# A change to a kernel

A Trainium2 kernel in raw Bass. Each change is traced through the code before it is run; then its result is given, and at the end why.

## The inputs

From the reference program:

~~~python
kernel_name = 'mk_seq_preln_d1_jaxref_r4_64e654'
~~~

The reference program's inputs, by name, type and shape:

~~~text
L0_attn_X: float32 [8, 2048, 256]
L0_attn_W_Q: float32 [256, 256]
L0_attn_W_K: float32 [256, 256]
L0_attn_W_V: float32 [256, 256]
L0_ffn_w_gate: float32 [704, 256]
L0_ffn_w_up: float32 [704, 256]
L0_ffn_w_down: float32 [256, 704]
~~~

## The kernel

This version passes the check below. Parts that the changes do not touch are left out, as marked.

~~~python
from contextlib import ExitStack
import numpy as np
import concourse.bass as bass
from concourse import mybir
F32 = mybir.dt.float32
F32R = mybir.dt.float32r
I32 = mybir.dt.int32
ALU = mybir.AluOpType
ACT = mybir.ActivationFunctionType
AX = mybir.AxisListType
P = 128
B, L, D = 8, 2048, 256
F = 704
KT = D // P
T = L // P
CH = 512
NC = L // CH
CT = CH // P
GAMMA, SCALE_BASE, EPS = 0.9, 512.0, 1e-5
ZERO_FROM = int(np.ceil(np.log(2.0 ** -126) / np.log(GAMMA)))
BAND = max(d for d in range(T) if d * P - (P - 1) < ZERO_FROM)
ND = 2 * BAND + 1
QB = 16
XB, HB = D // QB, F // QB
PIECES = [(0, 256), (256, 256), (512, F - 512)]
HK = -(-F // P)
HCOL = [min(k * P, F - P) for k in range(HK)]
WC = F * D // P
WB = WC // QB
MAGIC = 1.5 * 2.0 ** 22
EXPONENT = 0x7F800000
SIXTH = 1.0 / 6.0
BELOW = 1.0 - 2.0 ** -22
PASSES = ((0, 0), (0, 1), (1, 0))
PRIME = 3
RING = 3
XR = 4
W_SLOTS = 3
def band(t):
    return list(range(max(0, t - BAND), min(T, t + BAND + 1)))
def groups(t):
    bs = band(t)
    size = CT if 0 < t < T - 1 else CT - 1
    first = len(bs) % size or size
    return [bs[:first]] + [bs[i:i + size] for i in range(first, len(bs), size)]
# ... lines 46 to 49 left out
    def step(s, has, weights=False):
# ... lines 51 to 81 left out
def build(nc, X, WQ, WK, WV, WG, WU, WD, rot_tab, decay_tab, eye, out):
    first_plan, loop_plan, end_plan = plan_slots()
    NS0, NS = len(first_plan), len(loop_plan)
    assert NS % RING == 0
    NCH = B * NC
    with ExitStack() as ctx:
        def sb(name, shape, dt=F32):
            return ctx.enter_context(nc.sbuf_tensor(name, shape, dt))
        def sem(name):
# ... lines 91 to 124 stand in the diff
        aggr_pad = sb("aggr_pad", [P, 1])
        minus_half = sb("minus_half", [P, CT])
        smax, nmax = sb("smax", [P, 2]), sb("nmax", [P, 2])
        psum_row = sb("psum_row", [P, 2, 2])
# ... lines 129 to 139 stand in the diff
        pv_out, dn_out = acc[:, 0, :], acc[:, 1, :]
        t_bank = [ring[0], ring[1]]
        v_bank = [ring[2][:, :].rearrange("p (t d) -> p t d", t=2), acc[:, :, :]]
        ident_in, decay_in, wqkv_in = sem("ident_in"), sem("decay_in"), sem("wqkv_in")
        w_loaded = [sem(f"w_{n}_loaded") for n in ("gate", "up", "down")]
# ... lines 145 to 157 stand in the diff
        stored = [sem(f"stored{i}") for i in range(XR)]
        filled, hi_done, freed = sem("filled"), sem("hi_done"), sem("freed")
        scored, maxed, nmax_set, exped, summed, decayed = sem("scored"), sem("maxed"), sem("nmax_set"), sem("exped"), sem("summed"), sem("decayed")
        pv_done, dn_done, x1_done, y_done = sem("pv_done"), sem("dn_done"), sem("x1_done"), sem("y_done")
        ln2_step, ln2_var, ln2_rstd = sem("ln2_step"), sem("ln2_var"), sem("ln2_rstd")
        xq_step, xg_ready, xq_ready = sem("xq_step"), sem("xg_ready"), sem("xq_ready")
        x_levelled, h_levelled = sem("x_levelled"), sem("h_levelled")
        hq_step, hv_ready, hg_ready, hq_ready = sem("hq_step"), sem("hv_ready"), sem("hg_ready"), sem("hq_ready")
# ... lines 166 to 168 left out
        first, last = (0, 0, first_plan), (B - 1, NS0 + (B - 1) * NS, end_plan)
        def has(at, t):
            return t < T and (t >= 0 or at[2] is not first_plan)
        def tile(at, t):
            return at[0] * T + t
        def nth(at, *key):
            return at[1] + at[2][key]
        def bank(at, *key):
            before = 0 if at[2] is first_plan else NS0 if at[2] is loop_plan else NS0 + (B - 1) * NS
            return ring[(before + at[2][key]) % RING]
# ... lines 179 to 181 left out
        def blocks(ap):
            return ap.rearrange("p (b k) -> p b k", k=QB)
        def spread(ap, n):
            return ap.unsqueeze(2).to_broadcast([ap.shape[0], n, QB])
        def w_jobs(i):
            m, j = divmod(i, W_SLOTS)
            src = w_stage[m]
# ... lines 189 to 195 left out
            def to(piece):
                p0, w = PIECES[piece]
                return 2 * p0 + (w if up else 0)
            if j < KT:
                moves = [(r * P, src[:, r * D + j * P:r * D + (j + 1) * P]) for r in range(4)]
                return moves, [(0, P, n * 2 * P, 2 * P, lambda x, n=n: w_gu[x][:, j, to(n):to(n) + 2 * P]) for n in range(2)]
            moves = [(k * P, src[:, 4 * D + k * P:4 * D + (k + 1) * P]) for k in range(KT)] + [(KT * P, src[:, 5 * D:5 * D + P])]
            return moves, [(0, P, 0, 2 * P, lambda x: w_gu[x][:, :, to(2):to(2) + P]), (0, P, 2 * P, P, lambda x: w_gu[x][:, :, to(2) + P:to(2) + P + P // 2])]
        def w_view(ap, dst):
            return ap.rearrange("p (a n) -> p a n", a=dst.shape[1]) if len(dst.shape) == 3 else ap
# ... lines 206 to 212 stand in the diff
                rows = X[bass.ds(b * L + c * CH, CH), :].rearrange("(t p) d -> p t d", p=P)
# ... lines 214 to 223 stand in the diff
                if not keep:
                    sp.wait_ge(v_split, 2 * g + 2 + PRIME)
                    for x in range(2):
                        sp.dma_start(v_dram[to, c, x].rearrange("o p t d -> p (o t) d"), vals[x][:, tiles, :].bitcast(F32)).then_inc(v_out[c], 16)
# ... lines 228 to 265 stand in the diff
                sp.dma_start(x_res[:, t % XR, :], X[bass.ds(j * L + t * P, P), :]).then_inc(res_loaded[t % XR], 16)
            def store(j, t):
                sp.wait_ge(y_done, j * T + t + 1)
                sp.dma_start(out[bass.ds(j * L + t * P, P), :], x_res[:, t % XR, :]).then_inc(stored[t % XR], 16)
            def load_keys(j, c):
                sp.wait_ge(scored, 2 * (j * T + T - 1) + c // 2 + 1)
                for x in range(2):
                    sp.dma_start(keys[x][:, :, c * CH:(c + 1) * CH].bitcast(F32), k_dram[bass.ds(j + 1, 1), c, x].rearrange("o p k n -> p (o k) n")).then_inc(k_back[c], 16)
            def load_values(j, c):
                sp.wait_ge(pv_done, j * T + min(c * CT + CT - 1 + BAND, T - 1) + 1)
                for x in range(2):
                    sp.dma_start(vals[x][:, c * CT:(c + 1) * CT, :].bitcast(F32), v_dram[bass.ds(j + 1, 1), c, x].rearrange("o p t d -> p (o t) d")).then_inc(v_back[c], 16)
            def step(j, s, is_first, more):
# ... lines 279 to 288 stand in the diff
                        load_values(j, c)
                    if user >= T - 1 and s == 0 and not is_first:
                        load_values(j - 1, c)
# ... lines 292 to 305 stand in the diff
                for s in range(T):
                    step(j, s, False, True)
            for s in range(T):
                step(B - 1, s, False, False)
            for t in range(T - XR, T):
                store(B - 1, t)
            for i in range(XR):
                sp.wait_ge(stored[i], B * T // XR * 16)
        @block.tensor
        def _(pe):
# ... lines 316 to 323 left out
            def chunk_x(i, c):
                pe.wait_ge(xn_ready, i * NC + c + 1)
                for k in range(KT):
                    for t in range(CT):
                        mm = pe.transpose(t_bank[k][:, t * P:(t + 1) * P], x_in[c % 2][:, t, k * P:(k + 1) * P], ident[:])
                    mm.then_inc(xt_filled, 1)
            def chunk(i, c, following):
                g, x = i * NC + c, xT[c % 2]
                pe.wait_ge(xt_split, KT * g + KT)
                for o in range(4):
                    if o % 2 == 0:
                        pe.wait_ge(rotated, 2 * (g - 1) + o // 2 + 1 + PRIME)
# ... lines 336 to 341 left out
                for h in range(2):
                    pe.wait_ge(v_split, 2 * (g - 1) + h + 1 + PRIME)
# ... lines 344 to 351 left out
            with pe.Fori(0, B - 1) as i:
                for c in range(NC):
                    chunk(i, c, (i, c + 1) if c + 1 < NC else (i + 1, 0))
            for c in range(NC):
                chunk(B - 1, c, (B - 1, c + 1) if c + 1 < NC else None)
            def slot(at, *key):
                pe.wait_ge(freed, nth(at, *key) - (RING - 1) + PRIME)
                return bank(at, *key)
            def copied(at, *key):
# ... lines 361 to 367 stand in the diff
                    if o % 2 == 0 and (s or at[2] is not first_plan):
                        pe.wait_ge(exped, 2 * g - 1 + o // 2)
                    mm = product(score[:, o, :], lambda a, k: q_st[s % 2][:, a, k, :],
                                 lambda m, k: keys[m][:, k, o * CH:(o + 1) * CH], range(KT))
                    if o % 2:
                        mm.then_inc(scored, 1)
                    if o == 1:
                        attend_begun(at, s - 1)
            def weights(at, i):
                dst = slot(at, "w", i)
                pe.wait_ge(w_quant, i // W_SLOTS + 1)
# ... lines 379 to 398 left out
            def attend(at, t, meanwhile, later):
# ... lines 400 to 406 left out
                for g, bs in enumerate(gs):
# ... lines 408 to 412 left out
                    for kb in bs:
                        if at[2] is not first_plan and kb % CT == 0 and t == max(0, kb - BAND):
                            pe.wait_ge(v_back[kb // CT], batch * 32)
# ... lines 416 to 428 left out
            def h_transposed(at, t):
                if has(at, t):
                    pe.wait_ge(hq_ready, tile(at, t) + 1)
                    for h, ks in enumerate((range(0, CT), range(CT, HK))):
                        dst = slot(at, "hT", t, h)
                        for j, k in enumerate(ks):
                            mm = pe.transpose(dst[:, j * P:(j + 1) * P], hq[t % 2][:, HCOL[k]:HCOL[k] + P], ident[:])
                        mm.then_inc(filled, 1)
            def gate_up(at, t):
                if has(at, t):
                    copied(at, "xqT", t)
                    for p, (p0, w) in enumerate(PIECES):
                        dst = slot(at, "gu", t, p)
                        product(dst[:, 0:2 * w], lambda a, k: xqT[a][:, k, :],
                                lambda m, k: w_gu[m][:, k, 2 * p0:2 * (p0 + w)], range(KT)).then_inc(filled, 1)
# ... lines 444 to 449 stand in the diff
                        pe.wait_ge(x1_done, tile(at, t + 3) + 1)
                    product(dn_out, lambda a, k: hT[a][:, k, :], lambda m, k: w_dn[m][:, k, :],
                            range(HK)).then_inc(dn_done, 1)
# ... lines 453 to 462 left out
            pe.wait_ge(rotated, 2 * NCH + PRIME)
            pe.wait_ge(v_split, 2 * NCH + PRIME)
            for s in range(T):
                step(first, s)
            with pe.Fori(1, B) as j:
                at = later(j)
                for s in range(T):
                    step(at, s)
            for s in range(T, T + 4):
# ... lines 472 to 482 stand in the diff
                    if i < 2:
                        dst = dst.rearrange("p (e i) -> p e i", e=2)
                    act.activation(dst, src, ACT.Copy).then_inc(wqkv_hi, 1)
            def normalised(i, c):
                g, x = i * NC + c, x_in[c % 2]
                act.wait_ge(ln1_rstd, g + 1)
                for t in range(CT):
# ... lines 490 to 492 left out
                for t in range(CT):
                    op = act.activation(x[:, t, :], x[:, t, :], ACT.Copy, scale=rstd1[:, t:t + 1])
                op.then_inc(xn_ready, 1)
            def chunk_x(i, c):
                for k in range(KT):
                    act.wait_ge(xt_filled, KT * (i * NC + c) + k + 1 + PRIME)
                    act.activation(xT[c % 2][0][:, k, :], t_bank[k][:], ACT.Copy).then_inc(xt_hi, 1)
            def chunk_k(i, c):
# ... lines 501 to 513 stand in the diff
                    act.wait_ge(v_filled, 2 * (i * NC + c) + h + 1)
                    act.activation(vals[0][:, c * CT + 2 * h:c * CT + 2 * h + 2, :], v_bank[h], ACT.Copy).then_inc(v_hi, 1)
            def chunk(i, c, following):
                if following:
# ... lines 518 to 524 stand in the diff
            with act.Fori(0, B - 1) as i:
                for c in range(NC):
                    chunk(i, c, (i, c + 1) if c + 1 < NC else (i + 1, 0))
                    normalised(*((i, c + 2) if c + 2 < NC else (i + 1, c + 2 - NC)))
            for c in range(NC):
                chunk(B - 1, c, (B - 1, c + 1) if c + 1 < NC else None)
                if c + 2 < NC:
                    normalised(B - 1, c + 2)
            def upper(dst, src, at, *key):
                act.wait_ge(filled, nth(at, *key) + 1)
                act.activation(dst, src, ACT.Copy).then_inc(hi_done, 1)
            def weights(at, i):
                act.wait_ge(filled, nth(at, "w", i) + 1)
                for p0, p1, col, n, dst in w_jobs(i)[1]:
                    op = act.activation(dst(0), w_view(bank(at, "w", i)[p0:p1, col:col + n], dst(0)), ACT.Copy)
                op.then_inc(hi_done, 1)
# ... lines 541 to 543 left out
            def attend(at, t, gs):
                for g in gs:
                    n = len(groups(t % T)[g]) * P
                    upper(pT[g % 2][:, 0, 0:n], bank(at, "pT", t, g)[:, 0:n], at, "pT", t, g)
            def h_transposed(at, t):
                if has(at, t):
                    for h, n in enumerate((CT, HK - CT)):
                        upper(hT[0][:, h * CT:h * CT + n, :].rearrange("p k t -> p (k t)"),
                              bank(at, "hT", t, h)[:, 0:n * P], at, "hT", t, h)
# ... lines 553 to 559 stand in the diff
                                   score[:, 2 * h:2 * h + 2, :], ACT.Exp, bias=nmax[:, s % 2:s % 2 + 1],
                                   accum_out=psum_row[:, s % 2, h:h + 1]).then_inc(exped, 1)
                act.wait_ge(exped, 2 * g + 2)
                act.activation(rsum[:, s % 2:s % 2 + 1], psum_row[:, s % 2, 0:1], ACT.Identity,
                               bias=psum_row[:, s % 2, 1:2]).then_inc(summed, 1)
# ... lines 565 to 577 stand in the diff
                x_transposed(at, s - 2)
                attend(at, s - 1, range(2, n - 1))
                if n > 2:
                    attend(at, s - 1, range(n - 1, n))
                h_transposed(at, s - 4)
# ... lines 583 to 588 stand in the diff
                at = later(j)
                for s in range(T):
                    step(at, s)
            for s in range(T, T + 4):
                step(last, s)
        @block.gpsimd
# ... lines 595 to 603 stand in the diff
            def add_keys(i, c):
                pool.wait_ge(rotated, 2 * (i * NC + c) + 1 + PRIME)
# ... lines 606 to 620 stand in the diff
                pool.wait_ge(w_levelled, n + 1)
                pool.tensor_tensor(blocks(w_stage[n]), blocks(w_stage[n]), spread(ws[n], WB), ALU.mult).then_inc(w_quant, 1)
            rstd_chunk(0, 0)
            rstd_chunk(0, 1)
            with pool.Fori(0, B - 1) as i:
                for c in range(NC):
# ... lines 627 to 648 stand in the diff
                                       decay[:, off:off + (k1 - k0) * P], ALU.mult).then_inc(decayed, 1)
            def x_quantised(at, t):
                if has(at, t):
                    pool.wait_ge(xg_ready, tile(at, t) + 1)
                    pool.tensor_tensor(xv[:], xv[:], xe[:], ALU.subtract).then_inc(x_levelled, 1)
                    if has(at, t - 1):
                        pool.wait_ge(filled, nth(at, "xqT", t - 1) + 1)
                    pool.wait_ge(x_levelled, tile(at, t) + 1)
                    pool.tensor_tensor(blocks(xq[:]), blocks(xv[:]), spread(xs[:], XB), ALU.mult).then_inc(xq_ready, 1)
# ... lines 658 to 680 stand in the diff
            with pool.Fori(1, B) as j:
                at = later(j)
# ... lines 683 to 687 left out
        def _(dve):
            def chain(done, first):
                n = [0]
                def then(instruction):
                    n[0] += 1
                    instruction.then_inc(done, 1)
                def wait():
                    dve.wait_ge(done, first + n[0])
                return then, wait, lambda: n[0]
            def scales(then, wait, am, s, rs):
                then(dve.tensor_scalar(s, am, SIXTH, 1e-12, ALU.mult, ALU.max))
                wait()
                then(dve.reciprocal(rs, s))
            def levels(then, wait, v, e, last, meanwhile=lambda i: None):
                then(dve.tensor_scalar(e.bitcast(I32), v.bitcast(I32), EXPONENT, None, ALU.bitwise_and))
                meanwhile(1)
                wait()
                then(dve.tensor_scalar(e, e, 1.0, MAGIC, ALU.max, ALU.mult))
                meanwhile(2)
                wait()
# ... lines 708 to 714 stand in the diff
                        hi, lo = (x.rearrange("p (e i) -> p e i", e=2) for x in (hi, lo))
                    dve.wait_ge(wqkv_hi, i * KT + k + 1)
                    dve.tensor_tensor(lo, src, hi.bitcast(F32), ALU.subtract).then_inc(wqkv_lo, 1)
            def normalise(i, c):
                g = i * NC + c
                dve.wait_ge(x_loaded[c % 2], (i * (NC // 2) + c // 2) * 16 + 16)
                for t in range(CT):
                    dve.bn_stats(st1[:, t, :], x_in[c % 2][:, t, :]).then_inc(ln1_stat, 1)
                dve.wait_ge(ln1_stat, g * (2 * CT) + CT)
# ... lines 724 to 726 left out
                dve.wait_ge(ln1_stat, g * (2 * CT) + 2 * CT)
                if c or not isinstance(i, int) or i:
                    dve.wait_ge(xn_ready, g)
                dve.tensor_scalar(nmean1[:], mv1[:, :, 0], -1.0, None, ALU.mult)
                dve.tensor_scalar(var1[:], mv1[:, :, 1], EPS, None, ALU.add).then_inc(ln1_var, 1)
            def chunk_x(i, c):
                for k in range(KT):
                    dve.wait_ge(xt_hi, KT * (i * NC + c) + k + 1)
# ... lines 735 to 743 stand in the diff
                dve.tensor_tensor(buf[:, 2, :], odd, cos, ALU.mult)
                dve.tensor_tensor(buf[:, 3, :], even, sin, ALU.mult).then_inc(rotated, 1)
            def rotate_keys(i, c):
                if c or not isinstance(i, int) or i:
                    dve.wait_ge(k_split, i * NC + c)
# ... lines 749 to 755 stand in the diff
                    tiles = slice(c * CT + 2 * h, c * CT + 2 * h + 2)
                    dve.wait_ge(v_hi, 2 * (i * NC + c) + h + 1)
                    dve.tensor_tensor(vals[1][:, tiles, :], v_bank[h], vals[0][:, tiles, :].bitcast(F32), ALU.subtract).then_inc(v_split, 1)
            def chunk_k(i, c):
                cols = slice(c * CH, (c + 1) * CH)
                dve.wait_ge(k_hi, i * NC + c + 1)
                dve.tensor_tensor(keys[1][:, :, cols], rot_k[:, 0:4:2, :], keys[0][:, :, cols].bitcast(F32),
                                  ALU.subtract).then_inc(k_split, 1)
            def weights(n):
                then, wait, count = chain(w_step, n * NSTEP_W)
                dve.wait_ge(w_loaded[n], 16)
                then(dve.tensor_reduce(wam, blocks(w_stage[n]), AX.X, ALU.max, apply_absolute_value=True))
                wait()
                scales(then, wait, wam, ws[n], wrs)
                wait()
                then(dve.tensor_tensor(blocks(w_stage[n]), blocks(w_stage[n]), spread(wrs, WB), ALU.mult))
                wait()
                if n:
                    dve.wait_ge(w_levelled, n)
# ... lines 775 to 781 stand in the diff
                for c in range(NC):
                    rotate_keys(i, c)
                    rotate_queries(i, c)
                    chunk_x(*((i, c + 1) if c + 1 < NC else (i + 1, 0)))
# ... lines 786 to 799 left out
            def lower(dst, src, hi, at, *key):
                dve.wait_ge(hi_done, nth(at, *key) + 1)
                dve.tensor_tensor(dst, src, hi.bitcast(F32), ALU.subtract).then_inc(freed, 1)
            def weights_lower(at, i):
                dve.wait_ge(hi_done, nth(at, "w", i) + 1)
                for p0, p1, col, n, dst in w_jobs(i)[1]:
                    op = dve.tensor_tensor(dst(1), w_view(bank(at, "w", i)[p0:p1, col:col + n], dst(1)), dst(0).bitcast(F32), ALU.subtract)
                op.then_inc(freed, 1)
            def maxima(at, s, h):
# ... lines 809 to 811 left out
                dve.wait_ge(scored, 2 * g + h + 1)
                dve.tensor_reduce(smax[:, h:h + 1], score[:, 2 * h:2 * h + 2, :], AX.XY, ALU.max).then_inc(maxed, 1)
                if h:
                    dve.wait_ge(maxed, 2 * g + 2)
                    dve.tensor_scalar(nmax[:, s % 2:s % 2 + 1], smax[:, 0:1], smax[:, 1:2], -1.0, ALU.max, ALU.mult).then_inc(nmax_set, 1)
# ... lines 817 to 829 left out
            def residual(at, t):
# ... lines 831 to 833 left out
                then, wait, count = chain(ln2_step, g * NSTEP_LN2)
                dve.wait_ge(summed, g + 1)
                then(dve.reciprocal(rinv[:], rsum[:, t % 2:t % 2 + 1]))
                wait()
                dve.wait_ge(pv_done, g + 1)
                batch = at[0] if t >= 0 else at[0] - 1
                dve.wait_ge(res_loaded[t % XR], (batch * (T // XR) + t % T // XR) * 16 + 16)
                dve.scalar_tensor_tensor(x1, pv_out, rinv[:, 0:1], x1, ALU.mult, ALU.add).then_inc(x1_done, 1)
                dve.wait_ge(x1_done, g + 1)
                then(dve.bn_stats(st2[:], x1))
                wait()
                dve.memset(aggr_pad[:], 0.0)
                then(dve.bn_aggr(mv2[:], st2[:]))
                wait()
                dve.tensor_scalar(var2[:], mv2[:, 1:2], EPS, None, ALU.add).then_inc(ln2_var, 1)
                assert count() == NSTEP_LN2
            def x_scales(at, t, meanwhile):
# ... lines 851 to 855 left out
                then, wait, count = chain(xq_step, g * NSTEP_XQ)
# ... lines 857 to 861 left out
                wait()
                then(dve.tensor_reduce(xam[:], blocks(xv[:]), AX.X, ALU.max, apply_absolute_value=True))
                meanwhile(1)
                wait()
                scales(then, wait, xam[:], xs[:], xrs[:])
                meanwhile(2)
                assert count() == NSTEP_XQ - 3
            def x_levels(at, t, meanwhile):
# ... lines 870 to 873 left out
                then, wait, count = chain(xq_step, (tile(at, t) + 1) * NSTEP_XQ - 3)
                wait()
                then(dve.tensor_tensor(blocks(xv[:]), blocks(xv[:]), spread(xrs[:], XB), ALU.mult))
                meanwhile(0)
                wait()
                levels(then, wait, xv[:], xe[:], xg_ready, meanwhile)
                assert count() == 3
            def h_made(at, t, p):
# ... lines 882 to 908 stand in the diff
                    dve.wait_ge(dn_done, tile(at, t) + 1)
                    dve.tensor_tensor(x_res[:, t % XR, :], dn_out, x_res[:, t % XR, :], ALU.add).then_inc(y_done, 1)
            def step(at, s):
# ... lines 912 to 924 stand in the diff
                result(at, s - 4)
            for s in range(T):
                step(first, s)
            with dve.Fori(1, B) as j:
# ... lines 929 to 933 left out
def rotation_tables():
# ... lines 935 to 941 left out
    sin, cos, down = np.sin(angle), np.cos(angle), f(1.0) / scale
# ... lines 943 to 971 left out
~~~

## The check

Each version is built for the chip and then run in the instruction-level simulator with its race detector on. The run must end, and the outputs must be finite and agree with the reference within bounds. A version can fail by a data race, a semaphore race, a deadlock, NaN or inf, wrong values, a read of memory that it has not written, or a refusal by the build. The simulator fills memory that was never written with NaN and refuses most reads of bytes that still belong to an earlier tile. The race detector takes semaphore waits and drains, with what follows from them, as order. Queue order serves between TensorE's matmuls and transposes, except in the row-tile case below; on another engine it does not order a compute instruction's write after an earlier compute instruction's read, whatever the distance. It also counts as data races, when nothing orders them, two engines on one PSUM bank and 32-partition quadrant, reads included; two matmuls from different row tiles of one tiling mode into one bank and quadrant; and two Pool instructions in which different Q7 cores both read or both write the same 16 partitions, the cores being counted from each operand's start partition. A wait on an engine's compute instruction covers its earlier compute instructions. Most reads of SBUF or PSUM bytes last written under another tensor's name are refused, padding included.

## Change 1, to the kernel above

~~~diff
--- before.py
+++ after.py
@@ -91,34 +91,20 @@
             return ctx.enter_context(nc.semaphore(name))
         k_dram = nc.dram_tensor("k_dram", (B, NC, 2, P, KT, CH), F32, kind="Internal").ap()
         v_dram = nc.dram_tensor("v_dram", (B, NC, 2, P, CT, D), F32, kind="Internal").ap()
-        q_dram = nc.dram_tensor("q_dram", (B, NC, P, CT, 2, KT, P), F32, kind="Internal").ap()
+        q_dram = nc.dram_tensor("q_dram", (B, NC, P, KT, CH), F32, kind="Internal").ap()
         ident = sb("ident", [P, P])
-        decay = sb("decay", [P, ND * P])
-        w_in = [sb(f"w_in{i}", [P, KT, 3 * D], F32R) for i in range(2)]
-        w_gu = [sb(f"w_gu{i}", [P, KT, 2 * F], F32R) for i in range(2)]
-        w_dn = [sb(f"w_dn{i}", [P, HK, D], F32R) for i in range(2)]
         keys = [sb(f"keys{i}", [P, KT, L], F32R) for i in range(2)]
         vals = [sb(f"vals{i}", [P, T, D], F32R) for i in range(2)]
-        q_stage = sb("q_stage", [P, CT, 2, KT, P], F32R)
-        q_st = [sb(f"q_st{i}", [P, 2, KT, P], F32R) for i in range(2)]
-        xT0 = [sb(f"xT{i}", [P, KT, CH], F32R) for i in range(2)]
-        pT = [sb(f"pT{i}", [P, 2, CT * P], F32R) for i in range(2)]
-        xT = [xT0, pT]
-        tab = sb("tab", [P, 4, CH])
-        probs = sb("probs", [P, L])
-        rot_q = probs[:, :].rearrange("p (a n) -> p a n", a=4)
-        rot_k = sb("rot_k", [P, 4, CH])
-        h_buf = sb("h_buf", [P, 2 * F])
-        hv, he = (h_buf[:, i * F:(i + 1) * F] for i in range(2))
+        decay = sb("decay", [P, ND * P])
+        h_buf, hq_buf = [sb(f"h_buf{i}", [P, 2 * F]) for i in range(2)], sb("hq_buf", [P, 2 * F])
+        hv, he = ([x[:, i * F:(i + 1) * F] for x in h_buf] for i in range(2))
         silu = he
-        hq_buf = sb("hq_buf", [P, 2 * F])
         hq = [hq_buf[:, i * F:(i + 1) * F] for i in range(2)]
-        w_last = sb("w_last", [P, WC])
-        xqT = [sb(f"xqT{i}", [P, KT, P], F32R) for i in range(2)]
-        hT = [sb(f"hT{i}", [P, HK, P], F32R) for i in range(2)]
-        x_res = sb("x_res", [P, XR, D])
-        x_in = [sb("x_in", [P, CT, D]), x_res]
         xv, xe, xq = sb("xv", [P, D]), sb("xe", [P, D]), sb("xq", [P, D])
+        gate_in, down_in = sb("gate_in", [P, WC]), sb("down_in", [P, WC])
+        w_stage, w_exp = [gate_in[:, :], hq_buf[:, :], down_in[:, :]], h_buf[0][:, :]
+        wam, wrs = xv[:, 0:WB], xe[:, 0:WB]
+        ws = [xq[:, 0:WB], xq[:, P:P + WB], xv[:, P:P + WB]]
         st1, mv1, var1, rstd1 = sb("st1", [P, CT, 6]), sb("mv1", [P, CT, 2]), sb("var1", [P, CT]), sb("rstd1", [P, CT])
         nmean1 = sb("nmean1", [P, CT])
         st2, mv2, var2, rstd2 = sb("st2", [P, 6]), sb("mv2", [P, 2]), sb("var2", [P, 1]), sb("rstd2", [P, 1])
@@ -129,11 +115,26 @@
         zero, exp_ready = sb("zero", [P, 1]), sb("exp_ready", [P, 1])
         rsum, rinv = sb("rsum", [P, 2]), sb("rinv", [P, 1])
         xam, xs, xrs = (sb(n, [P, XB]) for n in ("xam", "xs", "xrs"))
-        ham, hs, hrs = (sb(n, [P, HB]) for n in ("ham", "hs", "hrs"))
-        w_stage = [decay[:, 0:WC], hq_buf[:, :], w_last[:, :]]
-        w_exp = h_buf[:, :]
-        wam, wrs = xv[:, 0:WB], xe[:, 0:WB]
-        ws = [xq[:, 0:WB], xq[:, P:P + WB], xv[:, P:P + WB]]
+        ham, hrs, hs = sb("ham", [P, HB]), sb("hrs", [P, HB]), [sb(f"hs{i}", [P, HB]) for i in range(2)]
+        with ExitStack() as early:
+            def sb1(name, shape, dt=F32):
+                return early.enter_context(nc.sbuf_tensor(name, shape, dt))
+            w_in = [sb1(f"w_in{i}", [P, KT, 3 * D], F32R) for i in range(2)]
+            xT = [[sb1(f"xT{i}{x}", [P, KT, CH], F32R) for x in range(2)] for i in range(2)]
+            tab = [sb1(f"tab{i}", [P, 4, CH]) for i in range(NC)]
+            x_in = [sb1(f"x_in{i}", [P, CT, D]) for i in range(2)]
+            rot_k, rot_q = sb1("rot_k", [P, 4, CH]), sb1("rot_q", [P, 4, CH])
+            q_stage = [sb1(f"q_stage{i}", [P, KT, CH]) for i in range(2)]
+        w_raw = rot_q[:, :, :].rearrange("p a n -> p (a n)")
+        w_gu = [sb(f"w_gu{i}", [P, KT, 2 * F], F32R) for i in range(2)]
+        w_dn = [sb(f"w_dn{i}", [P, HK, D], F32R) for i in range(2)]
+        probs = sb("probs", [P, L])
+        pT = [sb(f"pT{i}", [P, 2, CT * P], F32R) for i in range(2)]
+        q_raw = [sb(f"q_raw{i}", [P, KT, P]) for i in range(2)]
+        q_st = [sb(f"q_st{i}", [P, 2, KT, P], F32R) for i in range(2)]
+        xqT = [sb(f"xqT{i}", [P, KT, P], F32R) for i in range(2)]
+        hT = [sb(f"hT{i}", [P, HK, P], F32R) for i in range(2)]
+        x_res = sb("x_res", [P, XR, D])
         score = ctx.enter_context(nc.psum_tensor("score", [P, 4, CH], F32))
         ring = [ctx.enter_context(nc.psum_tensor(f"ring{i}", [P, CH], F32)) for i in range(RING)]
         acc = ctx.enter_context(nc.psum_tensor("acc", [P, 2, D], F32))
@@ -145,13 +146,14 @@
         constants_set, wqkv_hi, wqkv_lo = sem("constants_set"), sem("wqkv_hi"), sem("wqkv_lo")
         w_step, w_rounded, w_levelled, w_quant = sem("w_step"), sem("w_rounded"), sem("w_levelled"), sem("w_quant")
         x_loaded = [sem(f"x_loaded{i}") for i in range(2)]
-        tab_loaded = [sem(f"tab_{n}_loaded") for n in ("keys", "queries")]
+        tab_loaded = [sem(f"tab_loaded{i}") for i in range(NC)]
         ln1_stat, ln1_var, ln1_rstd, centred, xn_ready = sem("ln1_stat"), sem("ln1_var"), sem("ln1_rstd"), sem("centred"), sem("xn_ready")
         xt_filled, xt_hi, xt_split = sem("xt_filled"), sem("xt_hi"), sem("xt_split")
         proj_done, rotated, rot_added = sem("proj_done"), sem("rotated"), sem("rot_added")
         k_hi, k_split, q_hi, q_split = sem("k_hi"), sem("k_split"), sem("q_hi"), sem("q_split")
+        rows_zeroed = sem("rows_zeroed")
         v_filled, v_hi, v_split = sem("v_filled"), sem("v_hi"), sem("v_split")
-        k_out, v_out, q_out = [sem(f"k_out{i}") for i in range(NC)], [sem(f"v_out{i}") for i in range(NC)], sem("q_out")
+        k_out, v_out, q_out = [sem(f"k_out{i}") for i in range(NC)], [sem(f"v_out{i}") for i in range(NC)], [sem(f"q_out{i}") for i in range(2)]
         k_back, v_back = [sem(f"k_back{i}") for i in range(NC)], [sem(f"v_back{i}") for i in range(NC)]
         q_back = [sem(f"q_back{i}") for i in range(2)]
         res_loaded = [sem(f"res_loaded{i}") for i in range(4)]
@@ -206,7 +208,7 @@
         block = ctx.enter_context(nc.Block())
         @block.sync
         def _(sp):
-            for primed in (freed, rotated, xt_filled, v_split, q_out, *k_out, *v_out):
+            for primed in (freed, rotated, xt_filled, v_split, *k_out, *v_out, *q_out):
                 sp.sem_inc(primed, PRIME)
             def chunk_x(i, b, c, wait=True):
                 g = i * NC + c
@@ -214,10 +216,8 @@
                 if wait:
                     sp.wait_ge(xt_filled, KT * (g - 2) + KT + PRIME)
                 sp.dma_start(x_in[c % 2][:], rows).then_inc(x_loaded[c % 2], 16)
-            def chunk_tab(i, c, h, wait=True):
-                if wait:
-                    sp.wait_ge(rotated, 2 * (i * NC + c - 1) + h + 1 + PRIME)
-                sp.dma_start(tab[:, 2 * h:2 * h + 2, :], rot_tab[:, 2 * h:2 * h + 2, c * CH:(c + 1) * CH]).then_inc(tab_loaded[h], 16)
+            def chunk_tab(c):
+                sp.dma_start(tab[c][:], rot_tab[:, :, c * CH:(c + 1) * CH]).then_inc(tab_loaded[c], 16)
             def spill(i, b, c, keep=False):
                 g = i * NC + c
                 cols, tiles, to = slice(c * CH, (c + 1) * CH), slice(c * CT, (c + 1) * CT), bass.ds(b, 1)
@@ -228,38 +228,37 @@
                     sp.wait_ge(k_split, g + 1)
                     for x in range(2):
                         sp.dma_start(k_dram[to, c, x].rearrange("o p k n -> p (o k) n"), keys[x][:, :, cols].bitcast(F32)).then_inc(k_out[c], 16)
-                sp.wait_ge(q_split, g + 1)
-                sp.dma_start(q_dram[to, c].rearrange("o p t x k n -> p (o t x k n)"), q_stage[:].rearrange("p t x k n -> p (t x k n)").bitcast(F32)).then_inc(q_out, 16)
+                sp.wait_ge(rot_added, 2 * g + 2)
+                sp.dma_start(q_dram[to, c].rearrange("o p k n -> p (o k) n"), q_stage[c % 2][:]).then_inc(q_out[c % 2], 16)
             sp.dma_start(ident[:], eye).then_inc(ident_in, 16)
             chunk_x(0, 1, 0, False)
             for i, w in enumerate((WQ, WK, WV)):
-                sp.dma_start(probs[:, i * KT * D:(i + 1) * KT * D].rearrange("p (k n) -> p k n", k=KT),
+                sp.dma_start(w_raw[:, i * KT * D:(i + 1) * KT * D].rearrange("p (k n) -> p k n", k=KT),
                              w.rearrange("(k p) n -> p k n", p=P)).then_inc(wqkv_in, 16)
             chunk_x(0, 1, 1, False)
-            for h in range(2):
-                chunk_tab(0, 0, h, False)
-            for i, w in enumerate((WG, WU, WD)):
-                sp.dma_start(w_stage[i], w).then_inc(w_loaded[i], 16)
+            chunk_tab(0)
+            for c in range(1, NC):
+                chunk_tab(c)
+            chunk_x(0, 1, 2)
+            sp.dma_start(decay[:], decay_tab).then_inc(decay_in, 16)
             def chunks(i, b, following):
                 for c in range(NC):
-                    if c + 2 < NC:
-                        chunk_x(i, b, c + 2)
+                    if c + 3 < NC:
+                        chunk_x(i, b, c + 3)
                     elif following is not None:
-                        chunk_x(i + 1, following, c + 2 - NC)
-                    for h in range(2):
-                        if c + 1 < NC:
-                            chunk_tab(i, c + 1, h)
-                        elif following is not None:
-                            chunk_tab(i + 1, 0, h)
+                        chunk_x(i + 1, following, c + 3 - NC)
                     spill(i, b, c, following is None)
             with sp.Fori(0, B - 2) as i:
                 chunks(i, i + 1, i + 2)
             chunks(B - 2, B - 1, 0)
+            for i, w in enumerate((WG, WU, WD)):
+                sp.dma_start(w_stage[i], w).then_inc(w_loaded[i], 16)
             chunks(B - 1, 0, None)
-            def load_q(j, t, wait=True):
+            def load_q(j, t, more, wait=True):
                 if wait:
-                    sp.wait_ge(scored, 2 * (j * T + t - 2) + 2)
-                sp.dma_start(q_st[t % 2][:].rearrange("p x k n -> p (x k n)").bitcast(F32), q_dram[bass.ds(j, 1), t // CT, :, t % CT].rearrange("o p x k n -> p (o x k n)")).then_inc(q_back[t % 2], 16)
+                    sp.wait_ge(q_split, j * T + t - 1)
+                src = q_dram[bass.ds(j + t // T if more else j, 1), t % T // CT, :, :, t % CT * P:(t % CT + 1) * P]
+                sp.dma_start(q_raw[t % 2][:], src.rearrange("o p k n -> p (o k) n")).then_inc(q_back[t % 2], 16)
             def load_x(j, t, wait=True):
                 if wait:
                     sp.wait_ge(stored[t % XR], (j * (T // XR) + t // XR) * 16)
@@ -279,10 +278,8 @@
                 if s == T - 1 and more:
                     for c in range(NC):
                         load_keys(j, c)
-                if s + 2 < T:
-                    load_q(j, s + 2)
-                elif more:
-                    load_q(j + 1, s + 2 - T)
+                if s + 2 <= T or more:
+                    load_q(j, s + 2, more)
                 for c in range(NC):
                     user = c * CT + CT - 1 + BAND
                     if user + 1 == s and more:
@@ -292,14 +289,14 @@
                 if s >= XR or not is_first:
                     store(j, s - XR)
                 load_x(j, s, s >= XR or not is_first)
-            sp.wait_ge(q_out, NCH * 16 + PRIME)
-            load_q(0, 0, False)
-            load_q(0, 1, False)
+            for x in q_out:
+                sp.wait_ge(x, NCH // 2 * 16 + PRIME)
+            sp.wait_ge(rotated, 2 * NCH + PRIME)
+            load_q(0, 0, True, False)
+            load_q(0, 1, True, False)
             for c in range(NC):
                 sp.wait_ge(k_out[c], (B - 1) * 32 + PRIME)
                 sp.wait_ge(v_out[c], (B - 1) * 32 + PRIME)
-            sp.wait_ge(freed, nth(first, "w", W_SLOTS - 1) + 1 + PRIME)
-            sp.dma_start(decay[:], decay_tab).then_inc(decay_in, 16)
             for s in range(T):
                 step(0, s, True, True)
             with sp.Fori(1, B - 1) as j:
@@ -361,7 +358,7 @@
                 pe.wait_ge(freed, nth(at, *key) + 1 + PRIME)
             def scores(at, s):
                 g = tile(at, s)
-                pe.wait_ge(q_back[s % 2], (at[0] * (T // 2) + s // 2) * 16 + 16)
+                pe.wait_ge(q_split, g + 1)
                 for o in range(4):
                     if s == 0 and at[2] is not first_plan:
                         pe.wait_ge(k_back[o], at[0] * 32)
@@ -444,6 +441,8 @@
             def down(at, t):
                 if has(at, t):
                     copied(at, "hT", t, 1)
+                    if t == 0 and at[2] is first_plan:
+                        pe.wait_ge(rows_zeroed, 2)
                     if has(at, t - 1):
                         pe.wait_ge(y_done, tile(at, t))
                     if has(at, t + 3):
@@ -472,11 +471,11 @@
                 step(last, s)
         @block.scalar
         def _(act):
-            act.wait_ge(constants_set, 4)
+            act.wait_ge(constants_set, 2)
             act.wait_ge(wqkv_in, 48)
             for i in range(3):
                 for k in range(KT):
-                    src = probs[:, (i * KT + k) * D:(i * KT + k + 1) * D]
+                    src = w_raw[:, (i * KT + k) * D:(i * KT + k + 1) * D]
                     if i < 2:
                         src = src.rearrange("p (i e) -> p e i", e=2)
                     dst = w_in[0][:, k, i * D:(i + 1) * D]
@@ -501,13 +500,6 @@
                 act.wait_ge(k_out[c], i * 32 + PRIME)
                 act.wait_ge(rot_added, 2 * (i * NC + c) + 1)
                 act.activation(keys[0][:, :, c * CH:(c + 1) * CH], rot_k[:, 0:4:2, :], ACT.Copy).then_inc(k_hi, 1)
-            def chunk_q(i, c):
-                g = i * NC + c
-                act.wait_ge(q_out, g * 16 + PRIME)
-                act.wait_ge(rot_added, 2 * g + 2)
-                for k in range(KT):
-                    op = act.activation(q_stage[:, :, 0, k, :], rot_q[:, 2 * k, :].rearrange("p (t n) -> p t n", t=CT), ACT.Copy)
-                op.then_inc(q_hi, 1)
             def chunk_v(i, c):
                 act.wait_ge(v_out[c], i * 32 + PRIME)
                 for h in range(2):
@@ -518,7 +510,6 @@
                     chunk_x(*following)
                 chunk_k(i, c)
                 chunk_v(i, c)
-                chunk_q(i, c)
             normalised(0, 0)
             chunk_x(0, 0)
             normalised(0, 1)
@@ -553,7 +544,7 @@
             def exponentials(at, s):
                 g = tile(at, s)
                 if s == 0 and at[2] is first_plan:
-                    act.wait_ge(q_split, NCH)
+                    act.wait_ge(rot_added, 2 * NCH)
                 act.wait_ge(nmax_set, g + 1)
                 for h in range(2):
                     act.activation(probs[:, h * 2 * CH:(h + 1) * 2 * CH].rearrange("p (j n) -> p j n", j=2),
@@ -565,13 +556,21 @@
             def gate(at, t):
                 if has(at, t):
                     for p, (p0, w) in enumerate(PIECES):
-                        if p == 0 and (t or at[2] is not first_plan):
-                            act.wait_ge(h_levelled, tile(at, t))
+                        if p == 0 and has(at, t - 2):
+                            act.wait_ge(h_levelled, tile(at, t) - 1)
                         act.wait_ge(filled, nth(at, "gu", t, p) + 1)
-                        act.activation(silu[:, p0:p0 + w], bank(at, "gu", t, p)[:, 0:w], ACT.Silu).then_inc(hi_done, 1)
+                        act.activation(silu[t % 2][:, p0:p0 + w], bank(at, "gu", t, p)[:, 0:w], ACT.Silu).then_inc(hi_done, 1)
                     act.activation(exp_ready[:], zero[:], ACT.Exp)
+            def queries(at, s):
+                g = tile(at, s)
+                act.wait_ge(q_back[s % 2], (at[0] * (T // 2) + s // 2) * 16 + 16)
+                if s > 1 or at[2] is not first_plan:
+                    act.wait_ge(scored, 2 * g - 2)
+                act.activation(q_st[s % 2][:, 0, :, :], q_raw[s % 2][:], ACT.Copy).then_inc(q_hi, 1)
             def step(at, s):
                 n = len(groups((s - 1) % T)) if has(at, s - 1) else 0
+                if s < T:
+                    queries(at, s + 1)
                 attend(at, s - 1, range(min(n, 2)))
                 for i in ((range(4), range(4, 9))[s] if at[2] is first_plan and s < 2 else ()):
                     weights(at, i)
@@ -583,6 +582,7 @@
                 if s < T:
                     exponentials(at, s)
                 gate(at, s - 2)
+            queries(first, 0)
             for s in range(T):
                 step(first, s)
             with act.Fori(1, B) as j:
@@ -595,9 +595,7 @@
         def _(pool):
             pool.memset(minus_half[:], -0.5).then_inc(constants_set, 1)
             pool.memset(zero[:], 0.0).then_inc(constants_set, 1)
-            for i in range(2):
-                pool.memset(w_dn[i][0:HK * P - F, HK - 1, :].bitcast(F32), 0.0).then_inc(constants_set, 1)
-            pool.wait_ge(constants_set, 4)
+            pool.wait_ge(constants_set, 2)
             def rstd_chunk(i, c):
                 pool.wait_ge(ln1_var, i * NC + c + 1)
                 pool.tensor_tensor(rstd1[:], var1[:], minus_half[:], ALU.pow).then_inc(ln1_rstd, 1)
@@ -606,15 +604,11 @@
                 pool.tensor_tensor(rot_k[:, 0, :], rot_k[:, 0, :], rot_k[:, 1, :], ALU.subtract)
                 pool.tensor_tensor(rot_k[:, 2, :], rot_k[:, 2, :], rot_k[:, 3, :], ALU.add).then_inc(rot_added, 1)
             def add_queries(i, c):
-                pool.wait_ge(rotated, 2 * (i * NC + c) + 2 + PRIME)
-                pool.tensor_tensor(rot_q[:, 0, :], rot_q[:, 0, :], rot_q[:, 1, :], ALU.subtract)
-                pool.tensor_tensor(rot_q[:, 2, :], rot_q[:, 2, :], rot_q[:, 3, :], ALU.add).then_inc(rot_added, 1)
-            def split_queries(i, c):
-                pool.wait_ge(q_hi, i * NC + c + 1)
-                for k in range(KT):
-                    op = pool.tensor_tensor(q_stage[:, :, 1, k, :], rot_q[:, 2 * k, :].rearrange("p (t n) -> p t n", t=CT),
-                                            q_stage[:, :, 0, k, :].bitcast(F32), ALU.subtract)
-                op.then_inc(q_split, 1)
+                g = i * NC + c
+                pool.wait_ge(q_out[c % 2], (i * (NC // 2) + c // 2) * 16 + PRIME)
+                pool.wait_ge(rotated, 2 * g + 2 + PRIME)
+                pool.tensor_tensor(q_stage[c % 2][:, 0, :], rot_q[:, 0, :], rot_q[:, 1, :], ALU.subtract)
+                pool.tensor_tensor(q_stage[c % 2][:, 1, :], rot_q[:, 2, :], rot_q[:, 3, :], ALU.add).then_inc(rot_added, 1)
             def weights(n):
                 pool.wait_ge(w_rounded, n + 1)
                 pool.tensor_tensor(w_stage[n], w_stage[n], w_exp, ALU.subtract).then_inc(w_levelled, 1)
@@ -627,22 +621,30 @@
                     add_keys(i, c)
                     add_queries(i, c)
                     rstd_chunk(*((i, c + 2) if c + 2 < NC else (i + 1, c + 2 - NC)))
-                    split_queries(i, c)
             for c in range(NC):
                 add_keys(B - 1, c)
                 add_queries(B - 1, c)
                 if c + 2 < NC:
                     rstd_chunk(B - 1, c + 2)
-                split_queries(B - 1, c)
                 if c < 3:
                     weights(c)
+            for x in q_out:
+                pool.wait_ge(x, NCH // 2 * 16 + PRIME)
+            for i in range(2):
+                pool.memset(w_dn[i][0:HK * P - F, HK - 1, :].bitcast(F32), 0.0).then_inc(rows_zeroed, 1)
+            def queries(at, s):
+                g = tile(at, s)
+                pool.wait_ge(q_hi, g + 1)
+                pool.tensor_tensor(q_st[s % 2][:, 1, :, :], q_raw[s % 2][:], q_st[s % 2][:, 0, :, :].bitcast(F32), ALU.subtract).then_inc(q_split, 1)
             def rstd_tile(at, t):
                 if has(at, t):
                     pool.wait_ge(ln2_var, tile(at, t) + 1)
                     pool.tensor_tensor(rstd2[:], var2[:], minus_half[:, 0:1], ALU.pow).then_inc(ln2_rstd, 1)
-            def decays(at, s):
+            def decays(at, s, meanwhile):
                 pool.wait_ge(exped, 2 * tile(at, s) + 2)
-                for bs in groups(s):
+                for g, bs in enumerate(groups(s)):
+                    if g == 2:
+                        meanwhile()
                     k0, k1 = bs[0], bs[-1] + 1
                     off = (k0 - s + BAND) * P
                     pool.tensor_tensor(probs[:, k0 * P:k1 * P], probs[:, k0 * P:k1 * P],
@@ -658,23 +660,27 @@
             def h_scaled(at, t):
                 if has(at, t):
                     pool.wait_ge(hq_step, (tile(at, t) + 1) * NSTEP_HQ - 2)
-                    pool.tensor_tensor(blocks(hv), blocks(hv), spread(hrs[:], HB), ALU.mult).then_inc(hv_ready, 1)
+                    pool.tensor_tensor(blocks(hv[t % 2]), blocks(hv[t % 2]), spread(hrs[:], HB), ALU.mult).then_inc(hv_ready, 1)
             def h_quantised(at, t):
                 if has(at, t):
                     g = tile(at, t)
                     pool.wait_ge(hg_ready, g + 1)
-                    pool.tensor_tensor(hv, hv, he, ALU.subtract).then_inc(h_levelled, 1)
+                    pool.tensor_tensor(hv[t % 2], hv[t % 2], he[t % 2], ALU.subtract).then_inc(h_levelled, 1)
                     if has(at, t - 2):
                         pool.wait_ge(dn_done, g - 1)
                     pool.wait_ge(h_levelled, g + 1)
-                    pool.tensor_tensor(blocks(hq[t % 2]), blocks(hv), spread(hs[:], HB), ALU.mult).then_inc(hq_ready, 1)
+                    pool.tensor_tensor(blocks(hq[t % 2]), blocks(hv[t % 2]), spread(hs[t % 2][:], HB), ALU.mult).then_inc(hq_ready, 1)
             def step(at, s):
-                h_quantised(at, s - 3)
                 if s < T:
-                    decays(at, s)
-                rstd_tile(at, s - 1)
+                    queries(at, s + 1)
+                if s < T:
+                    decays(at, s, lambda: rstd_tile(at, s - 1))
+                else:
+                    rstd_tile(at, s - 1)
                 x_quantised(at, s - 1)
                 h_scaled(at, s - 2)
+                h_quantised(at, s - 3)
+            queries(first, 0)
             pool.wait_ge(decay_in, 16)
             for s in range(T):
                 step(first, s)
@@ -708,7 +714,7 @@
                 dve.scalar_tensor_tensor(v, v, BELOW, e, ALU.mult, ALU.add).then_inc(last, 1)
             for i in range(3):
                 for k in range(KT):
-                    src = probs[:, (i * KT + k) * D:(i * KT + k + 1) * D]
+                    src = w_raw[:, (i * KT + k) * D:(i * KT + k + 1) * D]
                     hi, lo = (w_in[x][:, k, i * D:(i + 1) * D] for x in range(2))
                     if i < 2:
                         src = src.rearrange("p (i e) -> p e i", e=2)
@@ -735,9 +741,9 @@
                     dve.tensor_tensor(xT[c % 2][1][:, k, :], t_bank[k][:], xT[c % 2][0][:, k, :].bitcast(F32), ALU.subtract).then_inc(xt_split, 1)
             def rotate(i, c, h, buf):
                 g = i * NC + c
-                dve.wait_ge(tab_loaded[h], g * 16 + 16)
+                dve.wait_ge(tab_loaded[c], 16)
                 dve.wait_ge(proj_done, 2 * g + h + 1)
-                cos, sin = tab[:, 2 * h, :], tab[:, 2 * h + 1, :]
+                cos, sin = tab[c][:, 2 * h, :], tab[c][:, 2 * h + 1, :]
                 even, odd = score[:, 2 * h, :], score[:, 2 * h + 1, :]
                 dve.tensor_tensor(buf[:, 0, :], even, cos, ALU.mult)
                 dve.tensor_tensor(buf[:, 1, :], odd, sin, ALU.mult)
@@ -749,7 +755,7 @@
                 rotate(i, c, 0, rot_k)
             def rotate_queries(i, c):
                 if c or not isinstance(i, int) or i:
-                    dve.wait_ge(q_split, i * NC + c)
+                    dve.wait_ge(rot_added, 2 * (i * NC + c))
                 rotate(i, c, 1, rot_q)
             def chunk_v(i, c):
                 for h in range(2):
@@ -775,7 +781,7 @@
                 levels(then, wait, w_stage[n], w_exp, w_rounded)
                 assert count() == NSTEP_W
             normalise(0, 0)
-            dve.wait_ge(constants_set, 4)
+            dve.wait_ge(constants_set, 2)
             normalise(0, 1)
             chunk_x(0, 0)
             with dve.Fori(0, B - 1) as i:
@@ -882,27 +888,27 @@
                 if has(at, t):
                     p0, w = PIECES[p]
                     dve.wait_ge(hi_done, nth(at, "gu", t, p) + 1)
-                    if p == 0 and has(at, t - 1):
-                        dve.wait_ge(hq_ready, tile(at, t))
-                    dve.tensor_tensor(hv[:, p0:p0 + w], silu[:, p0:p0 + w], bank(at, "gu", t, p)[:, w:2 * w], ALU.mult).then_inc(freed, 1)
+                    if p == 0 and has(at, t - 2):
+                        dve.wait_ge(hq_ready, tile(at, t) - 1)
+                    dve.tensor_tensor(hv[t % 2][:, p0:p0 + w], silu[t % 2][:, p0:p0 + w], bank(at, "gu", t, p)[:, w:2 * w], ALU.mult).then_inc(freed, 1)
             def h_scales(at, t, part):
                 if not has(at, t):
                     return
                 first = tile(at, t) * NSTEP_HQ
                 if part == 0:
                     dve.wait_ge(freed, nth(at, "gu", t, len(PIECES) - 1) + 1 + PRIME)
-                    dve.tensor_reduce(ham[:], blocks(hv), AX.X, ALU.max, apply_absolute_value=True).then_inc(hq_step, 1)
+                    dve.tensor_reduce(ham[:], blocks(hv[t % 2]), AX.X, ALU.max, apply_absolute_value=True).then_inc(hq_step, 1)
                 elif part == 1:
                     dve.wait_ge(hq_step, first + 1)
-                    dve.tensor_scalar(hs[:], ham[:], SIXTH, 1e-12, ALU.mult, ALU.max).then_inc(hq_step, 1)
+                    dve.tensor_scalar(hs[t % 2][:], ham[:], SIXTH, 1e-12, ALU.mult, ALU.max).then_inc(hq_step, 1)
                 else:
                     dve.wait_ge(hq_step, first + 2)
-                    dve.reciprocal(hrs[:], hs[:]).then_inc(hq_step, 1)
+                    dve.reciprocal(hrs[:], hs[t % 2][:]).then_inc(hq_step, 1)
             def h_levels(at, t):
                 if has(at, t):
                     then, wait, count = chain(hq_step, (tile(at, t) + 1) * NSTEP_HQ - 2)
                     dve.wait_ge(hv_ready, tile(at, t) + 1)
-                    levels(then, wait, hv, he, hg_ready)
+                    levels(then, wait, hv[t % 2], he[t % 2], hg_ready)
                     assert count() == 2
             def result(at, t):
                 if has(at, t):
@@ -912,13 +918,13 @@
                 n = len(groups((s - 1) % T)) if has(at, s - 1) else 0
                 maxima(at, s, 0)
                 attend(at, s - 1, range(min(n, 2)))
-                h_levels(at, s - 3)
                 maxima(at, s, 1)
                 for i in ((range(4), range(4, 9))[s] if at[2] is first_plan and s < 2 else ()):
                     weights_lower(at, i)
                 x_transposed(at, s - 2)
                 attend(at, s - 1, range(2, n))
                 h_transposed(at, s - 4)
+                h_levels(at, s - 3)
                 residual(at, s - 1)
                 x_scales(at, s - 1, lambda p: h_made(at, s - 2, p))
                 x_levels(at, s - 1, lambda i: h_scales(at, s - 2, i))
~~~

### Trace

1. The diff in order.
- `q_dram` becomes unsplit `(B, NC, P, KT, CH)`. `gate_in` and `down_in` are new, and `h_buf` and `hs` are doubled.
- An `early` stack holds `w_in`, `xT`, `tab`, `x_in`, `rot_k`, `rot_q` and `q_stage`. After it closes, `w_gu`, `w_dn`, `probs`, `pT`, `q_raw`, `q_st`, `xqT`, `hT` and `x_res` reuse the space.
- Semaphores: `tab_loaded` per chunk, `q_out` split in two, `rows_zeroed` new.
- SP: tables load once, x prefetch goes three chunks ahead, weights load before the last batch, and `load_q` fills `q_raw`.
- PE: `scores` waits on `q_split`; `down` waits on `rows_zeroed`.
- ACT and Pool: `queries` splits q per tile, `gate` uses parity buffers, the `w_dn` memsets move, and `h_quantised` and `rstd_tile` move.
- DVE: `tab[c]`, parity buffers, and a later `h_levels`.

2. Space in bytes per partition. Early: `w_in` 12288, `xT` 16384, `tab` 32768, `x_in` 8192, `rot_k` and `rot_q` 16384, `q_stage` 8192, total 94208. Late total is 69632, which is smaller. Lasting: `ident` 512, `keys` and `vals` 65536, `decay` 7680 (BAND 7, ND 15), `h_buf` 11264, `hq_buf` 5632, `xv/xe/xq` 3072, the two stages 11264, total 104960. The sum is 199168 plus about 2 KiB of small tensors, against about 212992 usable. It fits.

3. Overlay offsets from the start of the early region. Early: `w_in` 0–12288, `xT00` to 16384, `xT01` to 20480, `xT10` to 24576, `xT11` to 28672, `tab0` to 36864, `tab1` to 45056, `tab2` to 53248, `tab3` to 61440, `x_in0` to 65536, `x_in1` to 69632. Late: `w_gu` 0–22528, `w_dn0` to 28672, `w_dn1` to 34816, `probs` to 43008, `pT` to 51200, `q_raw` to 53248, `q_st` to 57344, `xqT` to 59392, `hT` to 65536, `x_res` to 69632. `rot_k`, `rot_q` and `q_stage` are not covered.

4. Do the `q_raw` loads and the `x_res` loads follow the early readers? SP waits `rotated` for `2 * NCH + PRIME`, so DVE has finished every `tab` read. That follows `proj_done`, which follows the last transposes of `x_in1`. `q_st` is written by ACT after `q_back`, hence later still. `w_gu` and `w_dn` weight copies follow `filled`, which PE issues after all projections. These close.

5. The Pool memsets: `pool.memset(w_dn[i][0:HK * P - F, HK - 1, :]...)`. Partitions are 0:64, block 5 of each tensor. For `w_dn0` the bytes are 22528 + 5*1024 = 27648 to 28672. That is the end of `xT11` (24576–28672), namely `xT[1][1]` with k = 1 and columns 256–511. For `w_dn1` the bytes are 33792–34816, inside `tab0`, whose last use is chunk 28; `rotated` covers it.

6. Who last reads `xT[1][1]`, k = 1, columns 256–511? Chunk c = 3 of the last batch, g = 31, on PE with `x = xT[c % 2]`. The loop `for o in range(4)` produces queries and keys and leads to `proj_done`. After it comes `for h in range(2): pe.wait_ge(v_split, 2 * (g - 1) + h + 1 + PRIME)`, the value products leading to `v_filled`. The product lines are left out, but values are projections of the same x, tokens 256–511 are tiles 2 and 3 (h = 1), and `PASSES` contains (1, 0), which uses the low half.

7. Does anything that Pool waits for cover those value products? Pool's `add_queries(B - 1, 3)` waits `rotated` for 2*31 + 2 + PRIME = 67. DVE raises it after `proj_done` reaches 64, which is raised by the o loop, before the value products. The final `q_out` waits need 16*16 + 3 = 259 each. The last DMA is from `spill(B-1, 0, 3, True)`. With `keep` true, the `v_split` and `k_split` waits under `if not keep` are skipped, and only `rot_added` for 64 is awaited. So `q_out` says nothing about `v_filled` or `v_split` at g = 31.

8. Other Pool waits before the memset: `weights(c)` runs only for c < 3, and `rstd_chunk` ends earlier. DVE's `rotate_queries` at g = 31 precedes its last `chunk_v`, so `rotated` cannot imply `v_split` 64 + PRIME. `rows_zeroed` orders the memset before `down`, not after the value matmuls. The memset and the g = 31 value reads by PE are therefore unordered. The Trainium skill's overview says engines synchronize only through semaphores, and no chain exists here.

9. Could the DMA time hide it? About 2 µs pass for `q_out`, so numbers may well survive, but time is not order for the detector. PE's own `v_split` waits hold its value products back only behind DVE's splits of chunk 30.

10. Deadlock in the new chain? `load_q(j, s + 2)` needs `q_split` of tile s; ACT's `queries(at, s + 1)` needs `scored` 2g with g = tile s, which is tile s-1 scored. At the last batch s = 15 asks for tile 128: SP loads it at s = 14 because `s + 2 <= T`, with `t % T` = 0 and batch j. It completes.

11. Parity buffers: `gate` for t waits `h_levelled` of t-2, the last `he` reader; `h_made` waits `hq_ready` of t-2; `hs[t % 2]` is rewritten two tiles later, and `hrs` is rewritten after DVE's `hv_ready` wait in `h_levels`. `decays` with g == 2 always fires: tile 0 has groups of 2, 3, 3 blocks, tile 1 of 1, 4, 4, and tile 7 has four groups.

12. Weighing: step 8 leaves a write by Pool and a read by PE on the same bytes with no semaphore between them, on every schedule. It is met at the end of the projection phase, before any other doubtful place. The forecast is a data race between the `w_dn[0]` memset and the last chunk's value projection reading `xT[1][1]`.

Verdict before the run: it fails with a data race (chance of passing: 10 in 100).

### Result

The version failed with a data race.

~~~text
RaceCondition: Single-core race (core 0)
WRITE(w_dn0) without proper synchronization with prior op READ(xT11) which is PE instruction #1786, but this WRITE is only synchronized with PE instructions through #1768.
Prior Instruction I-1521 :  PE Matmult out=[dt.float32@acc_set:[[512, 128], [1, 256]]] in=[dt.float32r@w_in0_set+1280:[[1536, 128], [1, 256]], dt.float32r@xT11_set+768:[[1024, 128], [1, 128]]] start_tensor_calc=False stop_tensor_calc=True tile_size=(128, 128) tile_position=(0, 0) 
Current Instruction I-8480 :  PL Memset wait:S[q_out1]>=259 out=[dt.float32@w_dn0_set+1280:[[1536, 64], [1, 256]]] mode=Const constant=0  update:S[rows_zeroed]++1
~~~

## Trying a fix

Steps 6 to 8 found this fault. The WRITE is Pool's memset of `w_dn0`; the READ is PE #1786, a value product taking `xT11` into `acc`, which is `v_bank[1]`. The wait `q_out1` >= 259 orders Pool only behind PE #1768. The memset needs a count raised after `v_filled`.

~~~diff
--- before.py
+++ after.py
@@ -631,4 +631,5 @@
             for x in q_out:
                 pool.wait_ge(x, NCH // 2 * 16 + PRIME)
+            pool.wait_ge(v_split, 2 * NCH + PRIME)
             for i in range(2):
                 pool.memset(w_dn[i][0:HK * P - F, HK - 1, :].bitcast(F32), 0.0).then_inc(rows_zeroed, 1)
~~~

`v_split` ends at 64 + 3 = 67, and its last increment follows `v_hi`, `v_filled` and thus the last value product. Both memsets then come after every read of `xT11`. No value work of chunk 31 needs a later Pool instruction, so no cycle arises. What remains is a second fault hidden by the first, in the overlay or the reordered tile steps; the printed counts for `q_split`, `h_levelled` and `hq_ready` close, so a pass is likely. Chance of passing: 84 in 100.

The patched version passed the check.

The run confirms that the added wait cures the race, and that the reordered tile steps and the count chains behind it end with right values; the patched version was not run on a chip. It gives up only the overlap of Pool's two memsets, and what Pool does after them, with the tail of the last value split. The whole change stays, and the printed lines show no other place to mend.

## Why change 1 failed

The deciding rule is in the Trainium skill's overview: engines run unsynchronized and are ordered only through semaphores. A wait on an earlier product of a phase therefore says nothing of a later product that reads the same operand.

Before the change `w_dn` had bytes of its own, and its rows were zeroed at the start. A chip is exposed too, since zeros could replace low halves still to be read, though timing may hide it (not run).

The trace in hindsight. The forecast was right. Steps 5 to 8 decided it and hold.

Step 6 rested on left-out product lines, and the message confirms the read. Step 8's place for the last `chunk_v` also rested on left-out lines; the message settles that Pool was not covered.

The trace named no second fault, and none showed. The patched version keeps the `load_q` chain and the parity buffers of steps 10 and 11, and it passes.

To carry over. When a released SBUF region is reused under new names, find for each first write into it the last reads and writes of exactly those bytes, on every engine and by every DMA, and check that the new write is ordered after all of them, not only after an earlier product of the same phase.
